# A change to a kernel

A Trainium2 kernel in raw Bass. Each change is traced through the code before it is run; then its result is given, and at the end why.

## The inputs

From the reference program:

~~~python
kernel_name = 'mk_adaln_d2_jaxref_r8_00ffd0'
~~~

The reference program's inputs, by name, type and shape:

~~~text
L0_attn_x: float32 [4, 1024, 128]
L0_attn_Wq: float32 [128, 128]
L0_attn_bq: float32 [128]
L0_attn_Wk: float32 [128, 128]
L0_attn_bk: float32 [128]
L0_attn_Wv: float32 [128, 128]
L0_attn_bv: float32 [128]
L0_attn_Wo: float32 [128, 128]
L0_attn_bo: float32 [128]
L0_ffn_Wqkv: float32 [6, 128, 3072]
L0_ffn_q_scale: float32 [6, 64]
L0_ffn_k_scale: float32 [6, 64]
L0_ffn_Wo: float32 [6, 1024, 128]
L0_ffn_ln_g: float32 [6, 128]
L0_ffn_ln_b: float32 [6, 128]
L0_ffn_W1: float32 [6, 128, 682]
L0_ffn_b1: float32 [6, 682]
L0_ffn_W2: float32 [6, 341, 128]
L0_ffn_b2: float32 [6, 128]
L0_c: float32 [4, 128]
L0_wmod: float32 [128, 768]
L1_attn_W_rvk: float32 [384, 128]
L1_attn_W_out: float32 [128, 128]
L1_attn_time_decay: float32 [128]
L1_attn_time_first: float32 [128]
L1_ffn_gate_w: float32 [8, 128]
L1_ffn_expert_w: float32 [8, 128, 128]
L1_ffn_expert_b: float32 [8, 128]
L1_ffn_combine_w: float32 [128, 128]
L1_c: float32 [4, 128]
L1_wmod: float32 [128, 768]
~~~

## The kernel

This version passes the check below. Parts that the changes do not touch are left out, as marked.

~~~python
from contextlib import ExitStack
import numpy as np
import concourse.bass as bass
from concourse import mybir
ALU = mybir.AluOpType
ACT = mybir.ActivationFunctionType
AX = mybir.AxisListType
F32 = mybir.dt.float32
BF16 = mybir.dt.bfloat16
I32 = mybir.dt.int32
U32 = mybir.dt.uint32
P = 128
BATCH = 4
SEQ = 1024
TOK = BATCH * SEQ
CH = 512
NCH = TOK // CH
DEPTH = 6
HEADS = 16
DH = 64
HALF = DH // 2
WIN = 32
PAIRS = HEADS // 2
BLK = 128
# ... lines 25 to 28 left out
NFB = -(-INNER // P)
FB = [min(P, INNER - P * j) for j in range(NFB)]
EXPERTS = 8
MASKED = -1.0e30
RSQRT_MAGIC = float(0x5F3759DF)
EPS = 1e-5
START = 1
def semaphores(nc, ctx, prefix):
    made = []
    def sem(name):
        made.append(ctx.enter_context(nc.semaphore(prefix + name)))
        return made[-1]
    return made, sem
class Links:
    def __init__(self, eng, sem):
        self.eng, self.sem, self.base, self.n = eng, sem, 0, 0
    def start(self, base):
        self.base, self.n = base, 0
    def __call__(self, ins):
        ins.then_inc(self.sem, 1)
        self.n += 1
        self.eng.wait_ge(self.sem, START + self.base + self.n)
# ... lines 51 to 54 left out
def newton_rsqrt(nc, link, y, v, a, last=None):
    link(nc.vector.tensor_scalar(y.bitcast(I32), v.bitcast(I32), -0.5, RSQRT_MAGIC, ALU.mult, ALU.add))
    for i in range(3):
        link(nc.vector.scalar_tensor_tensor(a, y, -0.5, v, ALU.mult, ALU.mult))
        link(nc.vector.tensor_tensor(a, a, y, ALU.mult))
        ins = nc.vector.scalar_tensor_tensor(y, a, 1.5, y, ALU.add, ALU.mult)
        if i < 2 or last is None:
            link(ins)
        else:
            ins.then_inc(last, 1)
# ... lines 65 to 67 left out
class LayerNorm:
    def __init__(self, nc, ctx, name, const, phase_sem):
        self.nc, self.const = nc, const
        sb = lambda s, sh: ctx.enter_context(nc.sbuf_tensor(f"{name}_{s}", sh, F32))
        sem = lambda s: phase_sem("ln_" + s)
        self.xc = sb("centred", [P, CH])
        self.sq = sb("squares", [P, CH])
        self.xn = sb("normed", [P, CH])
        self.var = sb("var", [P, 4])
        self.rstd = sb("rstd", [P, 4])
        self.tmp = sb("tmp", [P, 4])
        self.mean_ready, self.centred_ready, self.squares_ready = sem("mean_ready"), sem("centred_ready"), sem("squares_ready")
        self.var_ready, self.rstd_ready, self.spread_ready = sem("var_ready"), sem("rstd_ready"), sem("spread_ready")
        self.normed_ready, self.out_ready, self.links = sem("normed_ready"), sem("out_ready"), sem("links")
    def tensor(self, pe, n, src, wide, small):
        self.tensor_mean(pe, n, src, wide)
        self.tensor_var(pe, n, small)
        self.tensor_spread(pe, n, wide)
    def tensor_mean(self, pe, n, src, wide):
        nc, c = self.nc, self.const
        pe.wait_ge(self.normed_ready, START + n)
        nc.tensor.matmul(wide, c["mean_w"][:, :], src, start=True, stop=True).then_inc(self.mean_ready, 1)
# ... lines 90 to 93 left out
            ins = nc.tensor.matmul(small[:, k:k + 1], self.sq[:, k * P:(k + 1) * P], c["mean_w"][:, 0:1], start=True, stop=True)
        ins.then_inc(self.var_ready, 1)
    def tensor_spread(self, pe, n, wide):
        nc, c = self.nc, self.const
        pe.wait_ge(self.rstd_ready, START + n + 1)
        for k in range(4):
            ins = nc.tensor.transpose(wide[:, k * P:(k + 1) * P], self.rstd[:, k:k + 1].broadcast_to([P, P]), c["ident"][:, :])
        ins.then_inc(self.spread_ready, 1)
    def vector(self, dve, n, src, wide, small, gain):
        self.vector_centre(dve, n, src, wide)
        self.vector_rstd(dve, n, small)
        self.vector_normed(dve, n, wide, gain)
    def vector_centre(self, dve, n, src, wide):
        nc = self.nc
        dve.wait_ge(self.mean_ready, START + n + 1)
        nc.vector.tensor_tensor(self.xc[:, :], src, wide, ALU.subtract).then_inc(self.centred_ready, 1)
    def vector_rstd(self, dve, n, small):
        nc = self.nc
        link = Links(dve, self.links)
# ... lines 113 to 116 left out
        dve.sem_inc(self.rstd_ready, 1)
    def vector_normed(self, dve, n, wide, gain):
        nc = self.nc
        dve.wait_ge(self.spread_ready, START + n + 1)
        dve.wait_ge(self.out_ready, START + n)
        nc.vector.scalar_tensor_tensor(self.xn[:, :], self.xc[:, :], gain, wide, ALU.mult, ALU.mult).then_inc(self.normed_ready, 1)
    def scalar_squares(self, act, n):
        act.wait_ge(self.centred_ready, START + n + 1)
        self.nc.scalar.activation(self.sq[:, :], self.xc[:, :], ACT.Square).then_inc(self.squares_ready, 1)
    def vector_squares(self, dve, n):
        dve.wait_ge(self.centred_ready, START + n + 1)
        self.nc.vector.tensor_tensor(self.sq[:, :], self.xc[:, :], self.xc[:, :], ALU.mult).then_inc(self.squares_ready, 1)
    def pool_squares(self, pool, n):
        pool.wait_ge(self.centred_ready, START + n + 1)
        self.nc.gpsimd.tensor_tensor(self.sq[:, :], self.xc[:, :], self.xc[:, :], ALU.mult).then_inc(self.squares_ready, 1)
    def scalar_out(self, act, n, dsts, bias):
        act.wait_ge(self.normed_ready, START + n + 1)
        for ps, dst in dsts:
            ins = self.nc.scalar.activation(dst, self.xn[ps, :], ACT.Identity, bias=bias[ps, :])
        ins.then_inc(self.out_ready, 1)
def prepare(nc, const, t):
    ctx = ExitStack()
    with ctx:
        sb = lambda s, sh, dt=F32: ctx.enter_context(nc.sbuf_tensor("prep_" + s, sh, dt))
        sems, sem = semaphores(nc, ctx, "prep_")
# ... lines 142 to 147 left out
        loaded, silu_ready, mod_ready, links, ones = sem("loaded"), sem("silu_ready"), sem("mod_ready"), sem("links"), sem("ones")
        block = ctx.enter_context(nc.Block())
        mod = const["mod"]
        @block.sync
        def _(sp):
            for s in sems:
                sp.sem_inc(s, START)
            sp.dma_start(const["x"][:, :], t["xT"]).then_inc(loaded, 16)
            sp.dma_start(cT[:, :, :], t["cT"]).then_inc(loaded, 16)
            sp.dma_start(wmod[:, :, :], t["wmod"]).then_inc(loaded, 16)
            sp.dma_start(const["ident"][:, :], t["ident"]).then_inc(loaded, 16)
            sp.wait_ge(loaded, START + 64)
        @block.gpsimd
        def _(pool):
            nc.gpsimd.memset(const["mean_w"][:, :], 1.0 / P).then_inc(ones, 1)
        @block.scalar
        def _(act):
            act.wait_ge(loaded, START + 64)
# ... lines 166 to 175 left out
        def _(dve):
# ... lines 177 to 179 left out
            link(nc.vector.tensor_copy(mod[:, :], ps[:, 0:48]))
            m = mod[:, :].rearrange("p (b k j n) -> p b k j n", b=2, k=2, j=3)
            for b in range(2):
                link(nc.vector.tensor_scalar(m[:, b, :, 1, :], m[:, b, :, 1, :], 1.0, None, ALU.add))
                gate = m[:, b, :, 2, :]
                link(nc.vector.tensor_scalar(neg[:, b, :, :], gate, -1.0, None, ALU.mult))
                link(nc.vector.tensor_scalar(sign[:, b, :, :], gate, 0.0, 2.0, ALU.is_ge, ALU.mult))
                link(nc.vector.tensor_tensor(gate, gate, neg[:, b, :, :], ALU.max))
                link(nc.vector.tensor_scalar(gate, gate, 0.25, None, ALU.max))
                link(nc.vector.scalar_tensor_tensor(gate, sign[:, b, :, :], -1.0, gate, ALU.add, ALU.mult))
def modcol(const, block, which, b):
    at = (block * 6 + which) * BATCH + b
    return const["mod"][:, at:at + 1]
def theta_attention(nc, const, t):
    ctx = ExitStack()
    with ctx:
# ... lines 196 to 226 stand in the diff
                sp.sem_inc(s, START)
            sp.dma_start(w[:, :, :], t["att_w"]).then_inc(loaded, 16)
            sp.dma_start(bias[:, :], t["att_b"]).then_inc(loaded, 16)
# ... lines 230 to 349 stand in the diff
        sb = lambda s, sh, dt=F32: ctx.enter_context(nc.sbuf_tensor("loc_" + s, sh, dt))
        sems, sem = semaphores(nc, ctx, "loc_")
        ln = LayerNorm(nc, ctx, "loc_ln", const, sem)
        x, ident = const["x"], const["ident"]
        xa_pad, xb = sb("xa", [P, WIN + BATCH * SROW]), sb("xb", [P, BATCH, SROW])
        xaf, xbf = xa_pad[:, WIN:], xb[:, :, :].rearrange("p b s -> p (b s)")
        xa = xaf.rearrange("p (b s) -> p b s", b=BATCH)
        base_tab, tab = sb("base_tab", [P, 4, SEQ]), sb("tab", [P, 4, SEQ])
        ident16, mask = sb("ident16", [P, P], BF16), sb("mask", [P, BPS, 2 * WIN], BF16)
        head_sum = sb("head_sum", [P, WIN])
        wqk, wv, wo = sb("wqk", [P, 2, PAIRS * P]), sb("wv", [P, 2, PAIRS * DH]), sb("wo", [P, PAIRS, P])
        scales = sb("scales", [P, 2])
        kept = sb("kept", [P, BPS])
        w1, w2, fpar = sb("w1", [P, 2 * INNER]), sb("w2", [P, NFB, P]), sb("fpar", [P, 3 + 2 * NFB])
        mods = sb("mods", [P, 3])
        hs = sb("hs", [P, WIN + BLK])
        sq = sb("sq", [P, 2, PAIRS * BLK])
# ... lines 367 to 375 left out
        mx, ebias, total, recip = sb("mx", [P, HEADS]), sb("ebias", [P, HEADS]), sb("total", [P, HEADS]), sb("recip", [P, HEADS])
        probs = sb("probs", [P, PAIRS, 2, 2 * WIN])
        probsT = sb("probsT", [P, PAIRS, BLK])
        v = sb("v", [P, 4, PAIRS * DH])
        o, oT = sb("o", [P, PAIRS, 2, DH]), sb("oT", [P, PAIRS, BLK])
# ... lines 381 to 385 left out
        mods_ready, ln_in_done = sem("mods_ready"), sem("ln_in_done")
        aw, fw = sem("attn_weights"), sem("ffn_weights")
        hs_ready, qk_ps, sq_ready, rot, rope_add = sem("hs_ready"), sem("qk_ps"), sem("sq_ready"), sem("rot"), sem("rope_add")
        swap_ready = [sem("swap_q"), sem("swap_k")]
        v_ps, v_ready, norm_ps, nT_ready, nT_ps = sem("v_ps"), sem("v_ready"), sem("norm_ps"), sem("nT_ready"), sem("nT_ps")
        rnorm_ready, spread_ps, kr_ready, ktail = sem("rnorm_ready"), sem("spread_ps"), sem("kr_ready"), sem("ktail")
        sim_ps, ebias_ready, exp_ready, probsT_ps = sem("sim_ps"), sem("ebias_ready"), sem("exp_ready"), sem("probsT_ps")
        probsT_ready, pv_ps, o_ready = sem("probsT_ready"), sem("pv_ps"), sem("o_ready")
        oT_ps, oT_ready, wo_ps, xb_done = sem("oT_ps"), sem("oT_ready"), sem("wo_ps"), sem("xb_done")
        ff_ps, gelu_ready, hidden_ready, y_ps, xa_done = sem("ff_ps"), sem("gelu_ready"), sem("hidden_ready"), sem("y_ps"), sem("xa_done")
        links, late_links, flinks, passed = sem("links"), sem("late_links"), sem("flinks"), sem("passed")
# ... lines 397 to 423 left out
        def _(sp):
            for s in sems:
                sp.sem_inc(s, START)
            for name, dst in (("tables", base_tab), ("mask", mask32), ("head_sum", head_sum)):
                sp.dma_start(dst if name == "mask" else dst[:], t[name]).then_inc(consts, 16)
            def attn_weights(layer):
                sp.dma_start(wqk[:, :, :], t["wqk"][bass.ds(layer, 1)].rearrange("l p a n -> (l p) a n")).then_inc(aw, 16)
                sp.dma_start(wv[:, :, :], t["wv"][bass.ds(layer, 1)].rearrange("l p a n -> (l p) a n")).then_inc(aw, 16)
                sp.dma_start(wo[:, :, :], t["wo"][bass.ds(layer, 1)].rearrange("l p a n -> (l p) a n")).then_inc(aw, 16)
                sp.dma_start(scales[:, :], t["scales"][bass.ds(layer, 1)].rearrange("l p n -> (l p) n")).then_inc(aw, 16)
# ... lines 434 to 440 left out
            with sp.Fori(0, DEPTH) as layer:
                sp.wait_ge(xa_done, START + FL * layer)
                sp.dma_start(w1[:, :], t["w1"][bass.ds(layer, 1)].rearrange("l p n -> (l p) n")).then_inc(fw, 16)
                sp.dma_start(w2[:, :, :], t["w2"][bass.ds(layer, 1)].rearrange("l p j n -> (l p) j n")).then_inc(fw, 16)
                sp.dma_start(fpar[:, :], t["fpar"][bass.ds(layer, 1)].rearrange("l p n -> (l p) n")).then_inc(fw, 16)
# ... lines 446 to 489 left out
        def _(pe):
# ... lines 491 to 497 left out
            with pe.Fori(0, DEPTH) as layer:
                pe.wait_ge(aw, START + AW * layer + AW)
                pe.wait_ge(xa_done, START + FL * layer)
                def step(q, n, late, iq, i, li):
                    def project(k, banks, at):
                        src = xaf[:, bass.ds(col(at), BLK)]
                        for p in range(PAIRS):
                            ins = nc.tensor.matmul(pa[:, banks + p // 4, (p % 4) * BLK:(p % 4 + 1) * BLK], wqk[:, k, p * P:(p + 1) * P],
                                                   src, start=True, stop=True)
                        ins.then_inc(qk_ps, 1)
                    def values(first_window):
                        for w in range(first_window, first_window + 2):
                            for hp in range(2):
                                ins = nc.tensor.matmul(pw[hp * DH:(hp + 1) * DH, 2 + w % 2, :], hs[:, WIN * w:WIN * w + 2 * WIN], wv[:, hp, :],
                                                       start=True, stop=True, tile_position=(0, hp * DH))
                        ins.then_inc(v_ps, 1)
# ... lines 514 to 623 left out
        def _(act):
# ... lines 625 to 631 left out
            with act.Fori(0, DEPTH) as layer:
                def step(q, n, late, iq, i, li):
# ... lines 634 to 637 left out
                    def exponentials(hp, pairs):
                        if late is not None:
                            if pairs[0] == 0:
                                act.wait_ge(ebias_ready, START + 2 * late + hp + 1)
                            for p in pairs:
                                k = PAIRS * hp + p
                                ins = nc.scalar.activation(probs[:, p, hp, :], pw[:, hp, p * 2 * WIN:(p + 1) * 2 * WIN], ACT.Exp, bias=ebias[:, k:k + 1],
                                                           scale=rnorm[:, 2 * p + hp:2 * p + hp + 1], accum_out=total[:, k:k + 1])
                            if hp == 1 and pairs[-1] == PAIRS - 1:
                                ins.then_inc(exp_ready, 1)
                    def values_out(k):
                        if late is not None:
                            act.wait_ge(v_ps, START + 2 * late + k + 1)
                            nc.scalar.activation(v[:, 2 * k:2 * k + 2, :], pw[:, 2:4, :], ACT.Copy).then_inc(v_ready, 1)
# ... lines 652 to 676 left out
                def step(n, late, i, li):
                    if late is not None:
                        for j in range(NFB):
# ... lines 680 to 682 left out
                            nc.scalar.activation(gelu[0:FB[j], j % 2, :], pw[0:FB[j], j % 2, :], ACT.Gelu,
                                                 bias=fpar[0:FB[j], 3 + NFB + j:4 + NFB + j]).then_inc(gelu_ready, 1)
# ... lines 685 to 699 left out
                    ins = nc.vector.tensor_copy(mods[:, k:k + 1], const["mod"][:, bass.ds(b + (3 + k) * BATCH, 1)])
# ... lines 701 to 799 left out
                    nc.vector.scalar_tensor_tensor(x[lo:hi, b * SEQ:(b + 1) * SEQ], xa[lo:hi, b, shift:shift + SEQ], const["mod"][lo:hi, at:at + 1],
                                                   x[lo:hi, b * SEQ:(b + 1) * SEQ], ALU.mult, ALU.add)
def rwkv(nc, const, t):
    ctx = ExitStack()
    with ctx:
        sb = lambda s, sh, dt=F32: ctx.enter_context(nc.sbuf_tensor("wkv_" + s, sh, dt))
        sems, sem = semaphores(nc, ctx, "wkv_")
        ln = LayerNorm(nc, ctx, "wkv_ln", const, sem)
# ... lines 808 to 812 left out
        mods, gate = sb("mods", [P, 2]), sb("gate", [P, 1])
# ... lines 814 to 818 left out
        ps_ln = ctx.enter_context(nc.psum_tensor("wkv_ps_ln", [P, CH], F32))
        ps_small = ctx.enter_context(nc.psum_tensor("wkv_ps_small", [P, CH], F32))
        loaded, w_ready, mods_ready, init = sem("loaded"), sem("w_ready"), sem("mods_ready"), sem("init")
        proj_ps, proj_ready, arg_ready, exp_ready = sem("proj_ps"), sem("proj_ready"), sem("arg_ready"), sem("exp_ready")
        den_part, y_ready, out_ps, x_done, links, ln_links = sem("den_part"), sem("y_ready"), sem("out_ps"), sem("x_done"), sem("links"), sem("mod_links")
        block = ctx.enter_context(nc.Block())
        VL = 11
# ... lines 826 to 890 left out
        def _(dve):
# ... lines 892 to 896 left out
            def step(n, late):
# ... lines 898 to 900 left out
                    link(nc.vector.tensor_scalar(gate[:, :], const["mod"][:, bass.ds(late + 8 * BATCH, 1)], 0.5, None, ALU.mult))
# ... lines 902 to 913 left out
                        ins = nc.vector.tensor_copy(mods[:, i:i + 1], const["mod"][:, bass.ds(n + (6 + i) * BATCH, 1)])
# ... lines 915 to 918 left out
                if late is not None:
# ... lines 920 to 934 left out
                    cols = bass.ds(late * SEQ, SEQ)
# ... lines 936 to 938 left out
def mixture(nc, const, t, out):
    ctx = ExitStack()
    with ctx:
        sb = lambda s, sh, dt=F32: ctx.enter_context(nc.sbuf_tensor("moe_" + s, sh, dt))
        sems, sem = semaphores(nc, ctx, "moe_")
        ln = LayerNorm(nc, ctx, "moe_ln", const, sem)
        x, ident = const["x"], const["ident"]
        gate_w, ew, eb, cw = sb("gate_w", [P, EXPERTS]), sb("expert_w", [P, EXPERTS, P]), sb("expert_b", [P, EXPERTS]), sb("combine_w", [P, P])
        mods = sb("mods", [P, 2, 3])
# ... lines 948 to 950 left out
        probs, top, gates = sb("probs", [P, 4, EXPERTS]), sb("top", [P, 4, 8]), sb("gates", [P, 2, 4, EXPERTS])
# ... lines 952 to 954 left out
        pb = lambda n: ctx.enter_context(nc.psum_tensor("moe_ps_" + n, [P, CH], F32))
        ps_ln, ps_small, ps_c = pb("ln"), pb("small"), pb("c")
        ps_e, ps_g = [pb(f"e{i}") for i in range(2)], [pb(f"g{i}") for i in range(2)]
        loaded, mods_ready, logits_ps, centred, exp_ready, gates_ready = (sem(n) for n in ("loaded", "mods_ready", "logits_ps", "centred", "exp_ready", "gates_ready"))
        wide_ready, expert_ps, spread_ps, y_ready, yg_ready, c_ps, x_done, stored, links = (
# ... lines 960 to 962 left out
        VL = 15
# ... lines 964 to 1041 left out
        def _(dve):
            dve.wait_ge(loaded, START + 80)
            link = Links(dve, links)
            def step(n, late, buf, late_buf):
                def gated(e):
                    if late is not None:
                        dve.wait_ge(y_ready, START + EXPERTS * late + e + 1)
                        dve.wait_ge(spread_ps, START + EXPERTS * late + e + 1)
                        nc.vector.tensor_tensor(yg[:, e % 2, :], y[:, e % 2, :], ps_g[e % 2][:, :], ALU.mult).then_inc(yg_ready, 1)
                if n is not None:
                    link.start(n * VL)
                    if late is not None:
                        dve.wait_ge(x_done, START + late)
                    for i in range(3):
                        ins = nc.vector.tensor_copy(mods[:, buf, i:i + 1], const["mod"][:, bass.ds(n // 2 + (9 + i) * BATCH, 1)])
                    link(ins)
                    dve.sem_inc(mods_ready, 1)
# ... lines 1059 to 1067 left out
                if n is not None:
# ... lines 1069 to 1071 left out
                    nc.vector.tensor_tensor(logits[:, :, :], raw, bcast_last(one[:, :], EXPERTS), ALU.subtract).then_inc(centred, 1)
# ... lines 1073 to 1084 left out
                if n is not None:
# ... lines 1086 to 1094 left out
                    dve.sem_inc(gates_ready, 1)
# ... lines 1096 to 1098 left out
                if late is not None:
                    dve.wait_ge(c_ps, START + late + 1)
                    cols = bass.ds(late * CH, CH)
                    nc.vector.scalar_tensor_tensor(x[:, cols], ps_c[:, :], mods[:, late_buf, 2:3], x[:, cols], ALU.mult, ALU.add).then_inc(x_done, 1)
            chunks(dve, step)
def kernel_program(nc, t, out, phases=5):
    ctx = ExitStack()
    with ctx:
        sb = lambda s, sh, dt=F32: ctx.enter_context(nc.sbuf_tensor(s, sh, dt))
        const = {
            "x": sb("x", [P, TOK]), "ident": sb("ident", [P, P]), "mean_w": sb("mean_w", [P, P]),
            "mod": sb("mod", [P, 2 * 6 * BATCH]),
        }
# ... lines 1112 to 1122 left out
def store(nc, const, out):
    with ExitStack() as ctx:
        sems, sem = semaphores(nc, ctx, "store_")
# ... lines 1126 to 1128 left out
        def _(sp):
            for s in sems:
                sp.sem_inc(s, START)
            sp.dma_start(out, const["x"][:, :]).then_inc(stored, 16)
            sp.wait_ge(stored, START + 16)
def rotary_tables():
    half = np.arange(0, DH, 2, dtype=np.float32)
# ... lines 1136 to 1138 left out
    base = ((half + np.float32(0.4 * DH)) / np.float32(1.4 * DH)).astype(np.float32).astype(np.float64)
    scale = base[:, None] ** ((pos[None, :] - SEQ // 2) / (WIN // 2)).astype(np.float64)
    tabs = [8 * np.cos(freqs) * scale, 8 * np.sin(freqs) * scale, np.cos(freqs) / scale, np.sin(freqs) / scale]
    both = [np.concatenate([x, -x if k % 2 else x], 0) for k, x in enumerate(tabs)]
    return np.ascontiguousarray(np.stack([np.tile(x, (2, 1)) for x in both], 1).astype(np.float32))
def band_mask():
    m = np.full((4, WIN, BPS, 2, WIN), MASKED, np.float32)
    i, j = np.arange(WIN)[:, None], np.arange(WIN)[None, :]
    m[:, :, :, 0, :] = np.where(j >= i, 0.0, MASKED)[None, :, None, :]
    m[:, :, :, 1, :] = np.where(j <= i, 0.0, MASKED)[None, :, None, :]
    m[0, :, 0, 0, :] = MASKED
    return m.reshape(P, BPS * 2 * WIN)
def lay_out(i):
    a = {k: np.asarray(v) for k, v in i.items()}
    c = np.ascontiguousarray
    o = {}
    o["xT"] = c(a["L0_attn_x"].reshape(TOK, P).T)
# ... lines 1156 to 1162 stand in the diff
    o["gate_w"], o["combine_w"] = c(a["L1_ffn_gate_w"].T), c(a["L1_ffn_combine_w"].T)
    o["expert_w"], o["expert_b"] = c(a["L1_ffn_expert_w"].transpose(2, 0, 1)), c(a["L1_ffn_expert_b"].T)
    o["iota"] = np.ascontiguousarray(np.broadcast_to(np.arange(EXPERTS, dtype=np.float32), (P, 4, EXPERTS)))
    o["tables"], o["mask"] = rotary_tables(), band_mask()
    o["head_sum"] = np.repeat(np.eye(2, WIN, dtype=np.float32), DH, 0)
    wqkv = a["L0_ffn_Wqkv"]
    pad = lambda w: c(np.concatenate([w, np.zeros_like(w[:1])], 0))
    o["wqk"] = pad(wqkv[:, :, :2 * HEADS * DH].reshape(DEPTH, P, 2, HEADS * DH))
    o["wv"] = pad(wqkv[:, :, 2 * HEADS * DH:].reshape(DEPTH, P, PAIRS, 2, DH).transpose(0, 1, 3, 2, 4).reshape(DEPTH, P, 2, PAIRS * DH))
    o["wo"] = pad(a["L0_ffn_Wo"].reshape(DEPTH, PAIRS, P, P).transpose(0, 2, 1, 3))
    o["scales"] = pad(np.tile(np.stack([a["L0_ffn_q_scale"], a["L0_ffn_k_scale"]], 2), (1, 2, 1)))
    o["w1"] = c(a["L0_ffn_W1"])
    pad_rows = lambda w: np.concatenate([w, np.zeros((DEPTH, NFB * P - INNER) + w.shape[2:], np.float32)], 1)
    o["w2"] = c(pad_rows(a["L0_ffn_W2"]).reshape(DEPTH, NFB, P, P).transpose(0, 2, 1, 3))
    b1 = [pad_rows(a["L0_ffn_b1"][:, k * INNER:(k + 1) * INNER]).reshape(DEPTH, NFB, P).transpose(0, 2, 1) for k in range(2)]
    o["fpar"] = c(np.concatenate([a["L0_ffn_ln_g"][:, :, None], a["L0_ffn_ln_b"][:, :, None], a["L0_ffn_b2"][:, :, None]] + b1, 2))
# ... lines 1179 to 1191 left out
~~~

## The check

Each version is built for the chip and then run in the instruction-level simulator with its race detector on. The run must end, and the outputs must be finite and agree with the reference within bounds. A version can fail by a data race, a semaphore race, a deadlock, NaN or inf, wrong values, a read of memory that it has not written, or a refusal by the build. The simulator fills memory that was never written with NaN and refuses most reads of bytes that still belong to an earlier tile.

## Change 1, to the kernel above

~~~diff
--- before.py
+++ after.py
@@ -196,31 +196,33 @@
         sb = lambda s, sh, dt=F32: ctx.enter_context(nc.sbuf_tensor("att_" + s, sh, dt))
         pb = lambda s, sh: ctx.enter_context(nc.psum_tensor("att_ps_" + s, sh, F32))
         sems, sem = semaphores(nc, ctx, "att_")
-        ln = LayerNorm(nc, ctx, "att_ln", const, sem)
-        x = const["x"]
-        w = sb("w", [P, 4, P])
-        bias = sb("bias", [P, 4])
-        out_bias = sb("out_bias", [P, 1])
-        mods = sb("mods", [P, 3])
-        gated_bias = sb("gated_bias", [P, 1])
-        h = sb("h", [P, SEQ])
-        q, k, v = sb("q", [P, SEQ]), sb("k", [P, SEQ]), sb("v", [P, SEQ])
-        t1, t2, theta = sb("t1", [P, SEQ]), sb("t2", [P, SEQ]), sb("theta", [P, SEQ])
-        probs, probsT = sb("probs", [P, SEQ]), sb("probsT", [P, SEQ])
-        mx, shift, total, recip = sb("mx", [P, 1]), sb("shift", [P, 1]), sb("total", [P, 1]), sb("recip", [P, 1])
-        spread, oT, upd = sb("spread", [P, P]), sb("oT", [P, P]), sb("upd", [P, P])
-        ps_s = pb("scores", [P, SEQ])
-        ps_t = pb("probsT", [P, SEQ])
-        ps_ln, ps_small, ps_o, ps_y = pb("ln", [P, CH]), pb("small", [P, CH]), pb("o", [P, CH]), pb("y", [P, CH])
-        loaded, bias_ps, bias_ready, mods_ready = sem("loaded"), sem("bias_ps"), sem("bias_ready"), sem("mods_ready")
-        proj_ps, proj_ready, scores_ps, tanh_ready = sem("proj_ps"), sem("proj_ready"), sem("scores_ps"), sem("tanh_ready")
-        theta_ready, probs_ready, probsT_ps = sem("theta_ready"), sem("probs_ready"), sem("probsT_ps")
-        probsT_a, probsT_d = sem("probsT_act"), sem("probsT_dve")
-        recip_ready, pv_ps, o_ready, y_ps, x_done = sem("recip_ready"), sem("pv_ps"), sem("o_ready"), sem("y_ps"), sem("x_done")
-        links, setup_links, scores_used = sem("links"), sem("setup_links"), sem("scores_used")
+        x, mean_w, ident = const["x"], const["mean_w"], const["ident"]
+        NS = SEQ // P
+        STEPS = BATCH * NS
+        two = lambda s, sh: [sb(f"{s}{i}", sh) for i in range(2)]
+        w, bias = sb("w", [P, 4, P]), sb("bias", [P, 4])
+        w_out, out_bias, gated_bias = sb("w_out", [P, P]), sb("out_bias", [P, 1]), sb("gated_bias", [P, BATCH])
+        xc, sq, xn = sb("xc", [P, SEQ]), sb("sq", [P, SEQ]), sb("xn", [P, SEQ])
+        var, rstd, tmp = sb("var", [P, 2 * 4]), sb("rstd", [P, 2 * 4]), sb("tmp", [P, 2 * 4])
+        h, q, k, v = two("h", [P, SEQ]), two("q", [P, SEQ]), two("k", [P, SEQ]), two("v", [P, SEQ])
+        t1, t2, theta, probs = two("t1_", [P, SEQ]), two("t2_", [P, SEQ]), two("theta", [P, SEQ]), two("probs", [P, SEQ])
+        probsT = two("probsT", [P, SEQ])
+        mx, shift, total, recip = two("mx", [P, 1]), two("shift", [P, 1]), two("total", [P, 1]), two("recip", [P, 1])
+        spread, upd = sb("spread", [P, P]), sb("upd", [P, P])
+        ps_s, ps_t = [pb(f"scores{i}", [P, SEQ]) for i in range(2)], pb("probsT", [P, SEQ])
+        ps_o, ps_ln = pb("o", [P, CH]), pb("ln", [P, CH])
+        ps_var = ps_ln[:, 0:8]
+        loaded, setup_ps, setup_links, setup_done = sem("loaded"), sem("setup_ps"), sem("setup_links"), sem("setup_done")
+        mean_ps, xc_ready, sq_ready, var_ps, rstd_links, rstd_ready = (sem(s) for s in ("mean_ps", "xc_ready", "sq_ready", "var_ps", "rstd_links", "rstd_ready"))
+        lnspread_ps, xn_ready, h_ready = sem("lnspread_ps"), sem("xn_ready"), sem("h_ready")
+        qk_ps, qk_ready, v_ps, v_ready = sem("qk_ps"), sem("qk_ready"), sem("v_ps"), sem("v_ready")
+        scores_ps, tanhs_ready, mx_ready = sem("scores_ps"), sem("tanhs_ready"), sem("mx_ready")
+        scores_used, theta_ready, probs_ready, recip_ready = sem("scores_used"), sem("theta_ready"), sem("probs_ready"), sem("recip_ready")
+        probsT_ps, probsT_ready, recip_ps, pv_ps = sem("probsT_ps"), sem("probsT_ready"), sem("recip_ps"), sem("pv_ps")
+        spread_ready, upd_ready, x_done = sem("spread_ready"), sem("upd_ready"), sem("x_done")
         block = ctx.enter_context(nc.Block())
-        NS = SEQ // P
-        VL = 1 + 5 * NS
+        LINKS = 10
+        half = lambda c: slice(c * CH, (c + 1) * CH)
         @block.sync
         def _(sp):
             for s in sems:
@@ -230,120 +232,270 @@
             sp.wait_ge(loaded, START + 32)
         @block.tensor
         def _(pe):
+            def mean(b, c):
+                if b < BATCH:
+                    if c:
+                        pe.wait_ge(xc_ready, START + 2 * b + 1)
+                    else:
+                        pe.wait_ge(v_ready, START + 2 * b)
+                        pe.wait_ge(setup_done, START + 1)
+                    nc.tensor.matmul(ps_ln[:, :], mean_w[:, :], x[:, b * SEQ + c * CH:b * SEQ + (c + 1) * CH], start=True, stop=True).then_inc(mean_ps, 1)
+            def variances(b):
+                if b < BATCH:
+                    pe.wait_ge(xc_ready, START + 2 * b + 2)
+                    pe.wait_ge(sq_ready, START + 2 * b + 2)
+                    for i in range(8):
+                        ins = nc.tensor.matmul(ps_var[:, i:i + 1], sq[:, i * P:(i + 1) * P], mean_w[:, 0:1], start=True, stop=True)
+                    ins.then_inc(var_ps, 1)
+            def spread_rstd(b, c):
+                if b < BATCH:
+                    pe.wait_ge(rstd_ready, START + b + 1)
+                    if c:
+                        pe.wait_ge(xn_ready, START + 2 * b + 1)
+                    for i in range(4):
+                        ins = nc.tensor.transpose(ps_ln[:, i * P:(i + 1) * P], rstd[:, 4 * c + i:4 * c + i + 1].broadcast_to([P, P]), ident[:, :])
+                    ins.then_inc(lnspread_ps, 1)
+            def project(b, i):
+                if b < BATCH:
+                    pe.wait_ge(h_ready, START + 2 * b + i % 2 + 1)
+                    if i:
+                        pe.wait_ge(qk_ready, START + 4 * b + i)
+                    else:
+                        pe.wait_ge(xn_ready, START + 2 * b + 2)
+                    nc.tensor.matmul(ps_ln[:, :], w[:, i // 2, :], h[b % 2][:, half(i % 2)], start=True, stop=True).then_inc(qk_ps, 1)
+            def values(b, c):
+                if b < BATCH:
+                    if c:
+                        pe.wait_ge(v_ready, START + 2 * b + 1)
+                    else:
+                        pe.wait_ge(qk_ready, START + 4 * b + 4)
+                    for i in range(4):
+                        ins = nc.tensor.matmul(ps_ln[:, i * P:(i + 1) * P], h[b % 2][:, c * CH + i * P:c * CH + (i + 1) * P], w_out[:, :], start=True, stop=True)
+                    ins.then_inc(v_ps, 1)
+            def scores(s):
+                if s < STEPS:
+                    b, j = divmod(s, NS)
+                    pe.wait_ge(qk_ready, START + 4 * b + 4)
+                    if s >= 2:
+                        pe.wait_ge(scores_used, START + s - 1)
+                    for c in range(2):
+                        ins = nc.tensor.matmul(ps_s[s % 2][:, half(c)], q[b % 2][:, j * P:(j + 1) * P], k[b % 2][:, half(c)], start=True, stop=True)
+                    ins.then_inc(scores_ps, 1)
+            def across(s):
+                if 0 <= s < STEPS:
+                    pe.wait_ge(probs_ready, START + s + 1)
+                    if s:
+                        pe.wait_ge(probsT_ready, START + s)
+                    for i in range(NS):
+                        ins = nc.tensor.transpose(ps_t[:, i * P:(i + 1) * P], probs[s % 2][:, i * P:(i + 1) * P], ident[:, :])
+                    ins.then_inc(probsT_ps, 1)
+            def weighted(s):
+                if 0 <= s < STEPS:
+                    b, j = divmod(s, NS)
+                    pe.wait_ge(recip_ready, START + s + 1)
+                    if s:
+                        pe.wait_ge(upd_ready, START + s)
+                    nc.tensor.transpose(ps_o[:, P:2 * P], recip[s % 2][:, 0:1].broadcast_to([P, P]), ident[:, :]).then_inc(recip_ps, 1)
+                    pe.wait_ge(probsT_ready, START + s + 1)
+                    pe.wait_ge(v_ready, START + 2 * b + 2)
+                    for i in range(NS):
+                        ins = nc.tensor.matmul(ps_o[:, 0:P], v[b % 2][:, i * P:(i + 1) * P], probsT[s % 2][:, i * P:(i + 1) * P], start=i == 0, stop=i == NS - 1)
+                    ins.then_inc(pv_ps, 1)
             pe.wait_ge(loaded, START + 32)
-            nc.tensor.matmul(ps_y[:, 0:1], w[:, 3, :], bias[:, 2:3], start=True, stop=True).then_inc(bias_ps, 1)
-            pe.wait_ge(bias_ready, START + 1)
-            with pe.Fori(0, BATCH) as b:
-                for c in range(2):
-                    ln.tensor(pe, b * 2 + c, x[:, bass.ds(b * SEQ + c * CH, CH)], ps_ln[:, :], ps_small[:, 0:4])
-                pe.wait_ge(ln.out_ready, START + 2 * b + 2)
-                for i, dst in ((0, ps_s), (1, ps_t)):
-                    for c in range(2):
-                        ins = nc.tensor.matmul(dst[:, c * CH:(c + 1) * CH], w[:, i, :], h[:, c * CH:(c + 1) * CH], start=True, stop=True)
-                    ins.then_inc(proj_ps, 1)
-                pe.wait_ge(proj_ready, START + 3 * b + 1)
-                for j in range(NS):
-                    ins = nc.tensor.matmul(ps_s[:, j * P:(j + 1) * P], h[:, j * P:(j + 1) * P], w[:, 2, :], start=True, stop=True)
-                ins.then_inc(proj_ps, 1)
-                pe.wait_ge(proj_ready, START + 3 * b + 3)
-                for j in range(NS + 2):
-                    n = b * NS + j
-                    if j < NS:
-                        pe.wait_ge(scores_used, START + n)
-                        for c in range(2):
-                            ins = nc.tensor.matmul(ps_s[:, c * CH:(c + 1) * CH], q[:, j * P:(j + 1) * P], k[:, c * CH:(c + 1) * CH], start=True, stop=True)
-                        ins.then_inc(scores_ps, 1)
-                    if j >= 2:
-                        pe.wait_ge(o_ready, START + n - 1)
-                        nc.tensor.matmul(ps_y[:, 0:P], w[:, 3, :], oT[:, :], start=True, stop=True).then_inc(y_ps, 1)
-                    if 1 <= j <= NS:
-                        pe.wait_ge(probs_ready, START + n)
-                        for c in range(8):
-                            ins = nc.tensor.transpose(ps_t[:, c * P:(c + 1) * P], probs[:, c * P:(c + 1) * P], const["ident"][:, :])
-                        ins.then_inc(probsT_ps, 1)
-                        pe.wait_ge(recip_ready, START + n)
-                        nc.tensor.transpose(ps_o[:, P:2 * P], recip[:, 0:1].broadcast_to([P, P]), const["ident"][:, :])
-                        pe.wait_ge(probsT_a, START + n)
-                        pe.wait_ge(probsT_d, START + n)
-                        for c in range(8):
-                            ins = nc.tensor.matmul(ps_o[:, 0:P], v[:, c * P:(c + 1) * P], probsT[:, c * P:(c + 1) * P], start=c == 0, stop=c == 7)
-                        ins.then_inc(pv_ps, 1)
-                pe.wait_ge(x_done, START + NS * b + NS)
+            nc.tensor.matmul(ps_o[:, 0:1], w[:, 3, :], bias[:, 2:3], start=True, stop=True).then_inc(setup_ps, 1)
+            nc.tensor.matmul(ps_ln[:, 0:P], w[:, 2, :], w[:, 3, :], start=True, stop=True).then_inc(setup_ps, 1)
+            mean(0, 0)
+            mean(0, 1)
+            variances(0)
+            spread_rstd(0, 0)
+            spread_rstd(0, 1)
+            for i in range(4):
+                project(0, i)
+            scores(0)
+            values(0, 0)
+            for s in range(STEPS + 2):
+                b, j = divmod(s, NS)
+                across(s - 2)
+                if j == 0:
+                    values(b, 1)
+                if j == 1:
+                    mean(b + 1, 1)
+                if j == 4:
+                    spread_rstd(b + 1, 0)
+                if j == 6:
+                    project(b + 1, 1)
+                if j == 7:
+                    project(b + 1, 3)
+                    weighted(s - 2)
+                    scores(s + 1)
+                    values(b + 1, 0)
+                else:
+                    scores(s + 1)
+                    weighted(s - 2)
+                if j == 0:
+                    mean(b + 1, 0)
+                if j == 2:
+                    variances(b + 1)
+                if j == 4:
+                    spread_rstd(b + 1, 1)
+                if j == 5:
+                    project(b + 1, 0)
+                if j == 6:
+                    project(b + 1, 2)
         @block.scalar
         def _(act):
+            def squares(b, c):
+                if b < BATCH:
+                    act.wait_ge(xc_ready, START + 2 * b + c + 1)
+                    nc.scalar.activation(sq[:, half(c)], xc[:, half(c)], ACT.Square).then_inc(sq_ready, 1)
+            def h_out(b, c):
+                if b < BATCH:
+                    act.wait_ge(xn_ready, START + 2 * b + c + 1)
+                    nc.scalar.activation(h[b % 2][:, half(c)], xn[:, half(c)], ACT.Identity, bias=modcol(const, 0, 0, b)).then_inc(h_ready, 1)
+            def qk_out(b, i):
+                if b < BATCH:
+                    act.wait_ge(qk_ps, START + 4 * b + i + 1)
+                    nc.scalar.activation((q, k)[i // 2][b % 2][:, half(i % 2)], ps_ln[:, :], ACT.Identity, bias=bias[:, i // 2:i // 2 + 1]).then_inc(qk_ready, 1)
+            def values_out(b, c):
+                if b < BATCH:
+                    act.wait_ge(v_ps, START + 2 * b + c + 1)
+                    nc.scalar.activation(v[b % 2][:, half(c)], ps_ln[:, :], ACT.Copy).then_inc(v_ready, 1)
+            def tanhs(s):
+                if s < STEPS:
+                    act.wait_ge(scores_ps, START + s + 1)
+                    nc.scalar.activation(t1[s % 2][:, :], ps_s[s % 2][:, :], ACT.Tanh, scale=0.5)
+                    nc.scalar.activation(t2[s % 2][:, :], ps_s[s % 2][:, :], ACT.Tanh).then_inc(tanhs_ready, 1)
+            def exponentials(s):
+                if 0 <= s < STEPS:
+                    act.wait_ge(theta_ready, START + s + 1)
+                    nc.scalar.activation(probs[s % 2][:, :], theta[s % 2][:, :], ACT.Exp, bias=shift[s % 2][:, :], scale=0.15,
+                                         accum_out=total[s % 2][:, :]).then_inc(probs_ready, 1)
+            def across_out(s):
+                if 0 <= s < STEPS:
+                    act.wait_ge(probsT_ps, START + s + 1)
+                    if s >= 2:
+                        act.wait_ge(pv_ps, START + s - 1)
+                    nc.scalar.activation(probsT[s % 2][:, :], ps_t[:, :], ACT.Copy).then_inc(probsT_ready, 1)
             act.wait_ge(loaded, START + 32)
-            with act.Fori(0, BATCH) as b:
-                act.wait_ge(mods_ready, START + b + 1)
-                for c in range(2):
-                    n = b * 2 + c
-                    ln.scalar_squares(act, n)
-                    ln.scalar_out(act, n, [(slice(0, P), h[:, c * CH:(c + 1) * CH])], mods[:, 0:1])
-                act.wait_ge(proj_ps, START + 3 * b + 1)
-                nc.scalar.activation(q[:, :], ps_s[:, :], ACT.Identity, bias=bias[:, 0:1]).then_inc(proj_ready, 1)
-                act.wait_ge(proj_ps, START + 3 * b + 2)
-                nc.scalar.activation(k[:, :], ps_t[:, :], ACT.Identity, bias=bias[:, 1:2]).then_inc(proj_ready, 1)
-                act.wait_ge(proj_ps, START + 3 * b + 3)
-                nc.scalar.activation(v[:, :], ps_s[:, :], ACT.Copy).then_inc(proj_ready, 1)
-                for j in range(NS + 1):
-                    n = b * NS + j
-                    if j < NS:
-                        act.wait_ge(scores_ps, START + n + 1)
-                        for c in range(2):
-                            cols = slice(c * CH, (c + 1) * CH)
-                            nc.scalar.activation(t1[:, cols], ps_s[:, cols], ACT.Tanh, scale=0.5)
-                            nc.scalar.activation(t2[:, cols], ps_s[:, cols], ACT.Tanh).then_inc(tanh_ready, 1)
-                    if j >= 1:
-                        act.wait_ge(probsT_ps, START + n)
-                        nc.scalar.activation(probsT[:, 0:CH], ps_t[:, 0:CH], ACT.Copy).then_inc(probsT_a, 1)
-                    if j < NS:
-                        act.wait_ge(theta_ready, START + n + 1)
-                        nc.scalar.activation(probs[:, :], theta[:, :], ACT.Exp, bias=shift[:, :], scale=0.15, accum_out=total[:, :]).then_inc(probs_ready, 1)
+            squares(0, 0)
+            squares(0, 1)
+            h_out(0, 0)
+            h_out(0, 1)
+            for i in range(4):
+                qk_out(0, i)
+            for s in range(STEPS + 2):
+                b, j = divmod(s, NS)
+                exponentials(s - 2)
+                if j == 0:
+                    values_out(b, 0)
+                if j == 5:
+                    h_out(b + 1, 0)
+                if j == 6:
+                    qk_out(b + 1, 0)
+                if j == 7:
+                    qk_out(b + 1, 2)
+                tanhs(s)
+                across_out(s - 2)
+                if j == 0:
+                    values_out(b, 1)
+                if j == 1:
+                    squares(b + 1, 0)
+                if j == 2:
+                    squares(b + 1, 1)
+                if j == 5:
+                    h_out(b + 1, 1)
+                if j == 6:
+                    qk_out(b + 1, 1)
+                if j == 7:
+                    qk_out(b + 1, 3)
         @block.vector
         def _(dve):
             link = Links(dve, setup_links)
-            dve.wait_ge(loaded, START + 32)
-            dve.wait_ge(bias_ps, START + 1)
-            link(nc.vector.tensor_tensor(out_bias[:, :], ps_y[:, 0:1], bias[:, 3:4], ALU.add))
-            dve.sem_inc(bias_ready, 1)
-            link = Links(dve, links)
-            with dve.Fori(0, BATCH) as b:
-                link.start(b * VL)
-                for i in range(3):
-                    ins = nc.vector.tensor_copy(mods[:, i:i + 1], const["mod"][:, bass.ds(b + i * BATCH, 1)])
-                link(ins)
-                dve.sem_inc(mods_ready, 1)
-                nc.vector.tensor_tensor(gated_bias[:, :], mods[:, 2:3], out_bias[:, :], ALU.mult)
-                for c in range(2):
-                    ln.vector(dve, b * 2 + c, x[:, bass.ds(b * SEQ + c * CH, CH)], ps_ln[:, :], ps_small[:, 0:4], mods[:, 1:2])
-                for j in range(NS + 2):
-                    n = b * NS + j
-                    if j < NS:
-                        for c in range(2):
-                            cols = slice(c * CH, (c + 1) * CH)
-                            dve.wait_ge(tanh_ready, START + 2 * n + c + 1)
-                            ins = nc.vector.scalar_tensor_tensor(theta[:, cols], ps_s[:, cols], 0.0, t1[:, cols], ALU.max, ALU.add)
-                        link(ins)
-                        dve.sem_inc(scores_used, 1)
-                    if 1 <= j <= NS:
-                        dve.wait_ge(probsT_ps, START + n)
-                        nc.vector.tensor_copy(probsT[:, CH:], ps_t[:, CH:]).then_inc(probsT_d, 1)
-                    if j < NS:
-                        link(nc.vector.scalar_tensor_tensor(theta[:, :], theta[:, :], 2.0 / 3.0, t2[:, :], ALU.mult, ALU.add))
-                        link(nc.vector.tensor_reduce(mx[:, :], theta[:, :], AX.X, ALU.max))
-                        nc.vector.tensor_scalar(shift[:, :], mx[:, :], -0.15, None, ALU.mult).then_inc(theta_ready, 1)
-                    if j >= 2:
-                        dve.wait_ge(y_ps, START + n - 1)
-                        link(nc.vector.tensor_scalar(upd[:, :], ps_y[:, 0:P], mods[:, 2:3], gated_bias[:, 0:1], ALU.mult, ALU.add))
-                        cols = bass.ds(b * SEQ + (j - 2) * P, P)
-                        nc.vector.tensor_tensor(x[:, cols], x[:, cols], upd[:, :], ALU.add).then_inc(x_done, 1)
-                    if 1 <= j <= NS:
-                        dve.wait_ge(pv_ps, START + n)
-                        link(nc.vector.tensor_copy(spread[:, :], ps_o[:, P:2 * P]))
-                        nc.vector.tensor_tensor(oT[:, :], ps_o[:, 0:P], spread[:, :], ALU.mult).then_inc(o_ready, 1)
-                    if j < NS:
-                        dve.wait_ge(probs_ready, START + n + 1)
-                        nc.vector.reciprocal(recip[:, :], total[:, :]).then_inc(recip_ready, 1)
-                assert link.n == VL, link.n
+            dve.wait_ge(setup_ps, START + 2)
+            link(nc.vector.tensor_tensor(out_bias[:, :], ps_o[:, 0:1], bias[:, 3:4], ALU.add))
+            gates = const["mod"][:, 2 * BATCH:3 * BATCH]
+            nc.vector.tensor_scalar(gated_bias[:, :], gates, out_bias[:, 0:1], None, ALU.mult)
+            nc.vector.tensor_copy(w_out[:, :], ps_ln[:, 0:P]).then_inc(setup_done, 1)
+            link = Links(dve, rstd_links)
+            def centre(b, c):
+                if b < BATCH:
+                    dve.wait_ge(mean_ps, START + 2 * b + c + 1)
+                    nc.vector.tensor_tensor(xc[:, half(c)], x[:, b * SEQ + c * CH:b * SEQ + (c + 1) * CH], ps_ln[:, :], ALU.subtract).then_inc(xc_ready, 1)
+            def rstds(b):
+                if b < BATCH:
+                    link.start(LINKS * b)
+                    dve.wait_ge(var_ps, START + b + 1)
+                    link(nc.vector.tensor_scalar(var[:, :], ps_var, EPS, None, ALU.add))
+                    newton_rsqrt(nc, link, rstd[:, :], var[:, :], tmp[:, :], rstd_ready)
+            def normed(b, c):
+                if b < BATCH:
+                    dve.wait_ge(lnspread_ps, START + 2 * b + c + 1)
+                    if b:
+                        dve.wait_ge(h_ready, START + 2 * b - 1 + c)
+                    nc.vector.scalar_tensor_tensor(xn[:, half(c)], xc[:, half(c)], modcol(const, 0, 1, b), ps_ln[:, :], ALU.mult, ALU.mult).then_inc(xn_ready, 1)
+            def relu_terms(s):
+                if s < STEPS:
+                    i = s % 2
+                    dve.wait_ge(tanhs_ready, START + s + 1)
+                    if s >= 2:
+                        dve.wait_ge(probs_ready, START + s - 1)
+                    nc.vector.scalar_tensor_tensor(theta[i][:, :], ps_s[i][:, :], 0.0, t1[i][:, :], ALU.max, ALU.add).then_inc(scores_used, 1)
+            def row_maxima(s):
+                if 0 <= s < STEPS:
+                    dve.wait_ge(scores_used, START + s + 1)
+                    nc.vector.tensor_reduce(mx[s % 2][:, :], theta[s % 2][:, :], AX.X, ALU.max).then_inc(mx_ready, 1)
+            def shifts(s):
+                if 0 <= s < STEPS:
+                    dve.wait_ge(mx_ready, START + s + 1)
+                    nc.vector.tensor_scalar(shift[s % 2][:, :], mx[s % 2][:, :], -0.1, None, ALU.mult)
+            def tanh_terms(s):
+                if 0 <= s < STEPS:
+                    i = s % 2
+                    nc.vector.scalar_tensor_tensor(theta[i][:, :], theta[i][:, :], 2.0 / 3.0, t2[i][:, :], ALU.mult, ALU.add).then_inc(theta_ready, 1)
+            def reciprocals(s):
+                if 0 <= s < STEPS:
+                    dve.wait_ge(probs_ready, START + s + 1)
+                    if s >= 2:
+                        dve.wait_ge(recip_ps, START + s - 1)
+                    nc.vector.reciprocal(recip[s % 2][:, :], total[s % 2][:, :]).then_inc(recip_ready, 1)
+            def spread_out(s):
+                if s >= 0:
+                    dve.wait_ge(pv_ps, START + s + 1)
+                    nc.vector.tensor_copy(spread[:, :], ps_o[:, P:2 * P]).then_inc(spread_ready, 1)
+            def scaled(s):
+                if s >= 0:
+                    dve.wait_ge(spread_ready, START + s + 1)
+                    nc.vector.scalar_tensor_tensor(upd[:, :], ps_o[:, 0:P], modcol(const, 0, 2, s // NS), spread[:, :], ALU.mult, ALU.mult).then_inc(upd_ready, 1)
+            def added(s):
+                if s >= 0:
+                    dve.wait_ge(upd_ready, START + s + 1)
+                    cols = slice(s * P, (s + 1) * P)
+                    nc.vector.scalar_tensor_tensor(x[:, cols], upd[:, :], gated_bias[:, s // NS:s // NS + 1], x[:, cols], ALU.add, ALU.add).then_inc(x_done, 1)
+            centre(0, 0)
+            centre(0, 1)
+            rstds(0)
+            normed(0, 0)
+            normed(0, 1)
+            for s in range(STEPS + 3):
+                b, j = divmod(s, NS)
+                if j == 1:
+                    centre(b + 1, 0)
+                row_maxima(s - 1)
+                spread_out(s - 3)
+                shifts(s - 1)
+                scaled(s - 3)
+                reciprocals(s - 2)
+                tanh_terms(s - 1)
+                added(s - 3)
+                if j == 5:
+                    normed(b + 1, 1)
+                relu_terms(s)
+                if j == 1:
+                    centre(b + 1, 1)
+                if j == 3:
+                    rstds(b + 1)
+                if j == 4:
+                    normed(b + 1, 0)
 def local_layers(nc, const, t):
     ctx = ExitStack()
     with ctx:
@@ -1156,7 +1308,7 @@
     o["cT"] = c(np.stack([a["L0_c"].T, a["L1_c"].T], 1))
     o["wmod"] = c(np.stack([a["L0_wmod"], a["L1_wmod"]], 1))
     o["ident"] = np.eye(P, dtype=np.float32)
-    o["att_w"] = c(np.stack([a["L0_attn_" + n].T for n in ("Wq", "Wk", "Wv", "Wo")], 1))
+    o["att_w"] = c(np.stack([a["L0_attn_Wq"].T, a["L0_attn_Wk"].T, a["L0_attn_Wv"], a["L0_attn_Wo"].T], 1))
     o["att_b"] = c(np.stack([a["L0_attn_" + n] for n in ("bq", "bk", "bv", "bo")], 1))
     o["wkv_w"] = c(np.stack([a["L1_attn_W_rvk"][k * P:(k + 1) * P].T for k in range(3)] + [a["L1_attn_W_out"].T], 1))
     o["wkv_decay"] = c(np.stack([a["L1_attn_time_decay"], a["L1_attn_time_first"]], 1))
~~~

### Trace

1. The hunks in order.
   - Attention setup: drops `LayerNorm`. Adds paired `h q k v t1 t2 theta probs probsT mx shift total recip`, plus `w_out`, `xc sq xn`, `var rstd tmp` [P,8], and `gated_bias` [P,4]. PSUM becomes `scores0`, `scores1`, `probsT`, `o` and `ln`, with new semaphores and `LINKS = 10`.
   - PE: the `Fori` becomes unrolled Python over `STEPS = 32`. One bank, `ps_ln`, serves mean, variance, spread, q/k and v. Wo is folded into v.
   - ACT: same pipeline form, with `tanhs`, `exponentials` and `across_out` over the pairs.
   - DVE: the setup fold, layer norm pieces, `relu_terms`, `row_maxima`, `shifts` with -0.1, and the x update straight from `ps_o`.
   - `lay_out`: `att_w` slot 2 becomes Wv untransposed.

2. Space and names. PSUM per partition is 4+4 KiB scores, 4 KiB `probsT`, 2 KiB `o` and 2 KiB `ln`, 16 KiB in all and exactly eight banks. SBUF: pairs of 4 KiB for nine names make 72 KiB, `xc/sq/xn` 12 KiB, weights and small tiles about 4 KiB, and const about 17 KiB. That is near 105 KiB, far below about 208 KiB. The `att_` semaphores number 31. Generated names such as `att_t1_0` and `att_ps_scores1` do not collide.

3. Does the fold give the same product? Slot 2 is Wv [vo,in] and slot 3 is Wo.T [vo,out]. `matmul(ps_ln[:, 0:P], w[:, 2, :], w[:, 3, :])` gives Wv.T·Wo.T, [in,out]. `values` computes h.T·w_out, [token,out], and `weighted` then gives [out,query]. The bias path is Wo·bv + bo, as before. `scaled` and `added` give x + o·gate·recip + gate·out_bias. The gates slice 8:12 equals `modcol(const, 0, 2, b)`, and shift and gain are which = 0 and 1, as in the old `mods`. The algebra holds.

4. Is the -0.1 shift wrong? `row_maxima` now reads r+t1 before `tanh_terms`. The exponent is 0.15·((2/3)(r+t1)+t2) - 0.1·mx = 0.1(r+t1-mx)+0.15·t2, at most 0.15. The shift is constant along a row, and `total` is accumulated from the same exponentials, so softmax is unchanged.

5. Setup order. DVE has no `loaded` wait, yet reads `bias[:, 3:4]`. `dve.wait_ge(setup_ps, START + 2)` follows PE's wait on `loaded`, so the load is behind it. `out_bias` is linked before it serves as a scalar. `w_out` carries `setup_done`, which `mean(0,0)` waits for before overwriting `ps_ln`. The first `ps_o` overwrite, in `weighted(0)`, is later still.

6. Link count. The EPS add is 1, the magic step 1, and three rounds of 3 less the unlinked last make 8, so 10 = `LINKS`. Batch 1 waits from START+11. The last Newton instruction increments `rstd_ready` once per batch, matching `START + b + 1`.

7. `ps_ln` users for batch b, in order, each asked whether the prior reader is done.
   - mean 0 waits `v_ready` 2b, the previous `values_out(.,1)`. mean 1 waits `xc_ready` 2b+1.
   - variances waits `xc_ready` 2b+2. spread 0 waits `rstd_ready` b+1, after `ps_var` was read. spread 1 waits `xn_ready` 2b+1.
   - project 0 waits `xn_ready` 2b+2. projects 1..3 wait `qk_ready` 4b+i. values 0 waits 4b+4, and values 1 waits `v_ready` 2b+1.

   Every write sits behind the completed read, so no bank collision arises. The emitted order agrees across j=7 and the next j=0.

8. Score pair. `scores(s)` waits `scores_used` s-1, meaning `relu_terms(s-2)` is done, and that waited for both tanhs. For s=2 the count is 1, from step 0. While PE writes one pair of banks, ACT and DVE read the other. DVE reads only after `tanhs_ready`, so it does not meet ACT in a bank.

9. Is `t2[s%2]` overwritten early? `tanhs(s)` has no direct wait on `tanh_terms(s-2)`. In ACT's trip s, `exponentials(s - 2)` comes first and waits `theta_ready` s-1, which is that instruction's increment. For `t1` the `scores_used` chain closes it.

10. `theta`, `mx`, `shift`, `total`. `relu_terms(s)` waits `probs_ready` s-1, the last reader of `theta` and of `shift`. `row_maxima` waits `scores_used` s+1, and `shifts` waits `mx_ready`, which also puts `tanh_terms` behind the maximum's read. `shift` has no increment of its own. `tanh_terms` is later on DVE and increments `theta_ready`. The Trainium skill states a strict FIFO for the VectorE queue and that a next op not held may start earlier, so this rests on completion in order. Between the two stand `scaled` and `reciprocals` in full trips, while trips 1 and 2 have fewer. At s=0 (trip 1) `tanh_terms(0)` is a 1024-element operation directly behind a one-element write. Its completion comes after that write, since one datapath takes them in order. `total[i]` is rewritten at `exponentials(s)` after `theta_ready` s+1, issued in DVE trip s+1, behind `reciprocals(s-2)` in trip s.

11. `probs`, `probsT`, `recip`, `ps_t`. `exponentials(s)` in trip s+2 follows `across_out(s-2)` and its `probsT_ps` wait. `across_out(s)` waits `pv_ps` s-1. `across(s)` waits `probsT_ready` s. `reciprocals(s)` waits `recip_ps` s-1. Each names step s-2 (or s-1 for `ps_t`).

12. `ps_o`, `spread`, `upd`. `weighted(s)` waits `upd_ready` s, after both reads of the bank. The transpose finishes before the accumulation starts in columns 0:P, and no other group interleaves. `spread_out(s)` follows `pv_ps` s+1, hence `scaled(s-1)`. `scaled(s)` overwrites `upd`, read by `added(s-1)`. It waits `spread_ready` from an instruction issued after that `added`, which closes it.

13. Cross-batch tiles. `xn` half c waits `h_ready` 2b-1+c, exactly `h_out(b-1,c)`: b=1, c=0 gives 1. `h[b%2]`, `q`, `k` and `v` are reused two batches later. For `v`, ACT at trip 8b has waited `pv_ps` 8b-4, above the 8b-8 needed. `x` of batch b+1 is read by mean and centre before any `added` reaches those columns.

14. Deadlock, middle trips of batch 0.
    - Trip 1: DVE `centre(1,0)` needs the mean from the end of PE trip 0. PE `mean(1,1)` needs that centre, and `centre(1,1)` ends DVE trip 1.
    - Trip 2: PE variances at its end need `squares(1,1)`, after `across_out(0)`, whose `across(0)` opened PE trip 2.
    - Trip 4: PE `spread_rstd(1,0)` needs rstds from DVE trip 3. `spread_rstd(1,1)` at the end needs `normed(1,0)`, which needs tanhs(4). `scores(4)` was issued in PE trip 3.
    - Trip 5: `normed(1,1)`, `h_out(1,1)`, `project(1,0)` follow in that order.
    - Trip 6: project 1 needs qk_out 0 early in ACT trip 6, and project 2 needs qk_out 1 at its end, after `across_out(4)`.
    - Trip 7: `weighted(5)` precedes `scores(8)`, which waits qk_out 3 behind tanhs(7) and `across_out(5)`. `across_out(5)` needs `pv_ps` 4, from PE trip 5. No cycle.

15. Ends. PE and ACT run 34 trips and DVE 35. At s=33, `across(31)` and `weighted(31)` run; at s=34, `spread_out(31)`, `scaled(31)` and `added(31)`. Guards drop steps 32 and up and batch 4.

16. Operand legality. Each DVE instruction has at most one PSUM tensor input. The 1024-wide PSUM reads span two adjacent banks, and the Trainium skill says one instruction may read several. Matmul outputs are at most 512 columns inside one bank, and all writes are fp32.

17. Weighing. No fault was found. The riskiest new access is `tanhs(s)` overwriting `t2[s%2]`, closed by `act.wait_ge(theta_ready, START + s + 1)` in `exponentials(s - 2)` before it. The remaining doubt is the unsignalled `shift` write, resting on in-order completion on VectorE. A pass is expected.

Verdict before the run: it passes the check (chance of passing: 88 in 100).

### Result

The version passed the check. It also gave the right result on a Trainium2 chip.

## Why change 1 passed

A near version failed with a data race:

~~~text
PsumBankConflict: PSUM bank conflict (core 0): Activation READ(att_ps_scores0) and the earlier DVE READ(att_ps_scores0) both use PSUM bank 0, partitions 0-31, and nothing orders them: the earlier instruction is DVE instruction #32 and engine Activation is only synchronized with DVE instructions through #31.
Prior Instruction I-1630 : DVE TensorReduce wait:S[att_scores_ps]>=2 out=[dt.float32@att_mx0_set:[[1, 128], [1, 1]]] in=[dt.float32@att_ps_scores0_set:[[1024, 128], [1, 1024]]] op=AluOpType.max axis=AxisListType.X  update:S[att_mx_ready]++1
[cut]
~~~

From that version to this one (the hunks that bear on the fault; 9 others are left out):

~~~diff
--- before.py
+++ after.py
@@ -367,6 +364,6 @@
                 if s < STEPS:
                     act.wait_ge(scores_ps, START + s + 1)
-                    nc.scalar.activation(t1[s % 2][:, :], ps_s[s % 2][:, :], ACT.Tanh, scale=0.5).then_inc(tanh1_ready, 1)
-                    nc.scalar.activation(t2[s % 2][:, :], ps_s[s % 2][:, :], ACT.Tanh).then_inc(tanh2_ready, 1)
+                    nc.scalar.activation(t1[s % 2][:, :], ps_s[s % 2][:, :], ACT.Tanh, scale=0.5)
+                    nc.scalar.activation(t2[s % 2][:, :], ps_s[s % 2][:, :], ACT.Tanh).then_inc(tanhs_ready, 1)
             def exponentials(s):
                 if 0 <= s < STEPS:
@@ -437,21 +434,22 @@
                         dve.wait_ge(h_ready, START + 2 * b - 1 + c)
                     nc.vector.scalar_tensor_tensor(xn[:, half(c)], xc[:, half(c)], modcol(const, 0, 1, b), ps_ln[:, :], ALU.mult, ALU.mult).then_inc(xn_ready, 1)
-            def row_maxima(s):
-                if s < STEPS:
-                    dve.wait_ge(scores_ps, START + s + 1)
-                    nc.vector.tensor_reduce(mx[s % 2][:, :], ps_s[s % 2][:, :], AX.X, ALU.max).then_inc(mx_ready, 1)
-            def shifts(s):
-                if s < STEPS:
-                    dve.wait_ge(mx_ready, START + s + 1)
-                    nc.vector.tensor_scalar(shift[s % 2][:, :], mx[s % 2][:, :], 0.0, -0.1, ALU.max, ALU.mult)
-            def thetas(s):
+            def relu_terms(s):
                 if s < STEPS:
                     i = s % 2
-                    dve.wait_ge(tanh1_ready, START + s + 1)
+                    dve.wait_ge(tanhs_ready, START + s + 1)
                     if s >= 2:
                         dve.wait_ge(probs_ready, START + s - 1)
                     nc.vector.scalar_tensor_tensor(theta[i][:, :], ps_s[i][:, :], 0.0, t1[i][:, :], ALU.max, ALU.add).then_inc(scores_used, 1)
+            def row_maxima(s):
+                if 0 <= s < STEPS:
                     dve.wait_ge(scores_used, START + s + 1)
-                    dve.wait_ge(tanh2_ready, START + s + 1)
+                    nc.vector.tensor_reduce(mx[s % 2][:, :], theta[s % 2][:, :], AX.X, ALU.max).then_inc(mx_ready, 1)
+            def shifts(s):
+                if 0 <= s < STEPS:
+                    dve.wait_ge(mx_ready, START + s + 1)
+                    nc.vector.tensor_scalar(shift[s % 2][:, :], mx[s % 2][:, :], -0.1, None, ALU.mult)
+            def tanh_terms(s):
+                if 0 <= s < STEPS:
+                    i = s % 2
                     nc.vector.scalar_tensor_tensor(theta[i][:, :], theta[i][:, :], 2.0 / 3.0, t2[i][:, :], ALU.mult, ALU.add).then_inc(theta_ready, 1)
             def reciprocals(s):
@@ -480,17 +477,18 @@
             normed(0, 0)
             normed(0, 1)
-            for s in range(STEPS + 2):
+            for s in range(STEPS + 3):
                 b, j = divmod(s, NS)
                 if j == 1:
                     centre(b + 1, 0)
-                spread_out(s - 2)
-                row_maxima(s)
-                reciprocals(s - 1)
-                scaled(s - 2)
-                shifts(s)
-                added(s - 2)
+                row_maxima(s - 1)
+                spread_out(s - 3)
+                shifts(s - 1)
+                scaled(s - 3)
+                reciprocals(s - 2)
+                tanh_terms(s - 1)
+                added(s - 3)
                 if j == 5:
                     normed(b + 1, 1)
-                thetas(s)
+                relu_terms(s)
                 if j == 1:
                     centre(b + 1, 1)
~~~

The easiest place to break was the score banks, because ACT's two Tanh reads and the DVE read the same `ps_s` tile. Here the only DVE access is `relu_terms`. It waits `tanhs_ready` at `START + s + 1`, and that increment sits on the second Tanh, behind the first in ScalarE's strict FIFO. The maximum is then taken from `theta` in SBUF. ACT reads that pair again only after `scores(s)` has waited `scores_used` at `START + s - 1`, so the order holds in both directions.

The near version's `row_maxima` waited `scores_ps`, the same event that releases `tanhs`. The message names that pair: `TensorReduce` with `wait:S[att_scores_ps]>=2` (s = 0) reading `att_ps_scores0`, against an Activation read in bank 0, partitions 0-31, where ACT is synchronized only through DVE #31. Its `thetas` also read `ps_s` after `tanh1_ready` alone, while the second Tanh could still be reading. The message does not name that pair.

The deciding rule is in the message and in the Trainium skill's PSUM page: two engines on one bank × quadrant need an order, reads against reads included. The skill reports the hardware error and wrong data for overlapping ScalarE and VectorE reads. The near version on a chip: not run.

The trace in hindsight. The forecast was right. Step 8 decided it: "DVE reads only after `tanhs_ready`, so it does not meet ACT in a bank." Step 14 has one false sentence: "`normed(1,1)`, `h_out(1,1)`, `project(1,0)` follow in that order." `project(1,0)` waits `h_ready` at START+3, which `h_out(1,0)` meets, and `xn_ready` at START+4. It does not wait for `h_out(1,1)`. The no-cycle finding stands. Step 10 left the unsignalled `shift` write resting on in-order completion. The checker accepted it and the chip result was right, though that run is no proof of the ordering rule.

To carry over. When work on one PSUM tile is split between ScalarE and VectorE, check that every pair of their accesses to a bank is ordered, reads included. Two readers released by the same producer semaphore are not ordered with each other.
